# Four-layer graph network with attention and expert blocks on 256 nodes

A Trainium2 kernel in raw Bass, and a series of changes to it. Each change is traced through the code, then its result is given.

`build` records instructions in the queues `V`, `S`, `G`, `T` and `L`. `do` returns a token of semaphore and count, and `emit` puts a `wait_ge` in front of each instruction whose tokens that queue has not yet waited for. Node features stay in `x3`, weights come by DMA into the four `ring` slots and row vectors into the three `rows` slots, and scratch tensors are column ranges of `WK`. Matrix products and transposes go to eight PSUM banks that `bank()` deals out in rotation, and `b.free` holds the tokens of the reads that must end before the tensor engine writes a bank again. Each layer mixes nodes through edge counts or attention (`gat` for three of the graph steps' forms) and then applies a feed-forward or expert step that adds to `x3`.

## The inputs

The reference program's inputs, by name, type and shape:

~~~text
x: float32 [256, 768]
src: int32 [4096]
dst: int32 [4096]
edge_type_3: int32 [4096]
L0_gnn_query_embs: float32 [8, 64, 768]
L0_gnn_W_rel1: float32 [3, 768, 768]
L0_gnn_W_root1: float32 [768, 768]
L0_gnn_b1: float32 [768]
L0_gnn_W_rel2: float32 [3, 768, 768]
L0_gnn_W_root2: float32 [768, 768]
L0_gnn_b2: float32 [768]
L0_gnn_Wg: float32 [768, 1536]
L0_gnn_bg: float32 [768]
L0_gnn_Wq: float32 [768, 1536]
L0_gnn_bq: float32 [768]
L0_ffn_g1: float32 [768]
L0_ffn_b1: float32 [768]
L0_ffn_g2: float32 [768]
L0_ffn_b2: float32 [768]
L0_ffn_Wr: float32 [768]
L0_ffn_br: float32 []
L0_ffn_Wq: float32 [768, 768]
L0_ffn_bq: float32 [768]
L0_ffn_Wk: float32 [768, 768]
L0_ffn_bk: float32 [768]
L0_ffn_Wv: float32 [768, 768]
L0_ffn_bv: float32 [768]
L0_ffn_Wo: float32 [768, 768]
L0_ffn_bo: float32 [768]
L0_ffn_Wm: float32 [768, 768]
L0_ffn_bm: float32 [768]
L0_ffn_W1: float32 [768, 384]
L0_ffn_bf1: float32 [384]
L0_ffn_W2: float32 [384, 768]
L0_ffn_bf2: float32 [768]
L1_gnn_W1: float32 [768, 1024]
L1_gnn_a_src1: float32 [4, 256]
L1_gnn_a_dst1: float32 [4, 256]
L1_gnn_b1: float32 [1024]
L1_gnn_g1: float32 [1024]
L1_gnn_be1: float32 [1024]
L1_gnn_Wr1: float32 [768, 1024]
L1_gnn_br1: float32 [1024]
L1_gnn_W2: float32 [1024, 768]
L1_gnn_a_src2: float32 [1, 768]
L1_gnn_a_dst2: float32 [1, 768]
L1_gnn_b2: float32 [768]
L1_gnn_g2: float32 [768]
L1_gnn_be2: float32 [768]
L1_gnn_Wr2: float32 [1024, 768]
L1_gnn_br2: float32 [768]
L1_ffn_Wr: float32 [8, 768]
L1_ffn_Wi: float32 [8, 384, 768]
L1_ffn_bi: float32 [8, 384]
L1_ffn_Wo: float32 [8, 768, 384]
L1_ffn_bo: float32 [8, 768]
L2_gnn_W1: float32 [1024, 768]
L2_gnn_att_src1: float32 [8, 128]
L2_gnn_att_dst1: float32 [8, 128]
L2_gnn_b1: float32 [1024]
L2_gnn_W2: float32 [768, 1024]
L2_gnn_att_src2: float32 [1, 768]
L2_gnn_att_dst2: float32 [1, 768]
L2_gnn_b2: float32 [768]
L2_ffn_gate_w: float32 [8, 768]
L2_ffn_gate_b: float32 [8]
L2_ffn_W1: float32 [8, 768, 768]
L2_ffn_B1: float32 [8, 768]
L2_ffn_W3: float32 [8, 768, 768]
L2_ffn_B3: float32 [8, 768]
L2_ffn_W2: float32 [8, 384, 768]
L2_ffn_B2: float32 [8, 768]
L2_ffn_Ws1: float32 [768, 768]
L2_ffn_Bs1: float32 [768]
L2_ffn_Ws3: float32 [768, 768]
L2_ffn_Bs3: float32 [768]
L2_ffn_Ws2: float32 [384, 768]
L2_ffn_Bs2: float32 [768]
L3_gnn_W: float32 [64, 64]
L3_gnn_attn_l: float32 [1, 12, 64]
L3_gnn_attn_r: float32 [1, 12, 64]
L3_gnn_W_res: float32 [64, 64]
L3_ffn_W_qkv: float32 [2304, 768]
L3_ffn_b_qkv: float32 [2304]
L3_ffn_W_gate: float32 [8, 768]
L3_ffn_b_gate: float32 [8]
L3_ffn_A: float32 [8, 16, 768]
L3_ffn_B_lora: float32 [8, 2304, 16]
L3_ffn_W_proj: float32 [768, 768]
L3_ffn_b_proj: float32 [768]
~~~

## The kernel

This version passes the check below. Parts that the changes do not touch are left out, as marked.

~~~python
from contextlib import ExitStack
import concourse.bass as bass
from concourse import mybir
P = 128
F32 = mybir.dt.float32
BF16 = mybir.dt.bfloat16
I32 = mybir.dt.int32
ALU = mybir.AluOpType
ACT = mybir.ActivationFunctionType
AX = mybir.AxisListType
N = 256
D = 768
KT = 6
NSLOT = 4
SLOT = 4608
NROW = 3
BIG = -1.0e30
NEDGE_T = 32
COLS = {}
def _cols():
    at = 0
    for name, n in [
# ... lines 23 to 34 left out
NCOL = _cols()
class Queue:
    def __init__(self, sem):
        self.sem, self.count, self.items = sem, 0, []
    def do(self, fn, *after):
        self.count += 1
        self.items.append((after, fn, self.sem, 1))
        return (self.sem, self.count)
    def quiet(self, fn, *after):
        self.items.append((after, fn, None, 0))
    def dma(self, fn, sem, *after):
        self.items.append((after, fn, sem, 16))
    def emit(self, eng):
        seen = {}
        for after, fn, sem, inc in self.items:
            for s, v in after:
                if seen.get(id(s), 0) < v:
                    eng.wait_ge(s, v)
                    seen[id(s)] = v
            ins = fn(eng)
            if sem is not None:
                ins.then_inc(sem, inc)
class Bank:
    def __init__(self, t):
        self.t, self.free = t, ()
class Slot:
    def __init__(self, ap, sem):
        self.ap, self.sem, self.loads, self.free = ap, sem, 0, ()
def build(nc, dr, out, dbg=None):
    ctx = ExitStack()
    with ctx:
        def sb(name, n, dt=F32):
            return ctx.enter_context(nc.sbuf_tensor(name, [P, n], dt))
        def newsem(name):
            return ctx.enter_context(nc.semaphore(name))
        banks = [Bank(ctx.enter_context(nc.psum_tensor(f"ps{i}", [P, 512], F32))) for i in range(8)]
        ring = [Slot(sb(f"w{i}", SLOT), newsem(f"s_w{i}")) for i in range(NSLOT)]
        rows = [Slot(sb(f"r{i}", 1024), newsem(f"s_r{i}")) for i in range(NROW)]
        X = sb("X", 1536)
        XN = sb("XN", 1536)
# ... lines 75 to 77 left out
        NM = sb("NM", 512)
# ... lines 79 to 81 left out
        SM = sb("SM", 3072)
        WK = sb("WK", 18432)
        s_v, s_s, s_g, s_t = newsem("s_v"), newsem("s_s"), newsem("s_g"), newsem("s_t")
        s_x, s_c, s_e, s_q, s_out, s_dbg = (newsem(n) for n in ("s_x", "s_c", "s_e", "s_q", "s_out", "s_dbg"))
        V, S, G, T, L = Queue(s_v), Queue(s_s), Queue(s_g), Queue(s_t), Queue(None)
# ... lines 87 to 89 left out
        XT = XTt[:, :].rearrange("p (k n) -> p k n", k=KT)
        AhT = AhTt[:, :].rearrange("p (r k n) -> p r k n", r=3, k=2)
        Cn3, NM3, C13, NM13 = (t[:, :].rearrange("p (m s) -> p m s", m=2) for t in (Cn, NM, C1, NM1))
        def col(name, i=0, n=None):
            a, w = COLS[name]
            return cp[:, a + i:a + i + (w - i if n is None else n)]
        ident = col("ident")
        sm_at = [0]
        def small(n):
            a = sm_at[0]
            sm_at[0] += n
            assert sm_at[0] <= 3072
            return SM[:, a:a + n]
        def wk(_at, **kw):
            n = 1
            for v in kw.values():
                n *= v
            names = list(kw)
            v = WK[:, _at:_at + n]
            if len(names) == 1:
                return v
            return v.rearrange("p (%s) -> p %s" % (" ".join(names), " ".join(names)),
                               **{k: kw[k] for k in names[:-1]})
        turn = [0, 0]
        def load(name, width, index=None):
            s = ring[turn[0] % NSLOT]
            turn[0] += 1
            src = dr[name] if index is None else dr[name][index]
            L.dma(lambda e, s=s, src=src: e.dma_start(s.ap[:, 0:width], src), s.sem, *s.free)
            s.loads += 1
            s.tok = (s.sem, 16 * s.loads)
            return s
        def wv(s, a, kt, n):
            return s.ap[:, a:a + kt * n].rearrange("p (k n) -> p k n", k=kt)
        def load_row(name, width, parts=None):
            s = rows[turn[1] % NROW]
            turn[1] += 1
            if parts is None:
                L.dma(lambda e, s=s: e.dma_start(s.ap[:, 0:width], dr[name].partition_broadcast(P)), s.sem, *s.free)
            else:
                L.dma(lambda e, s=s: e.dma_start(s.ap[0:parts, 0:width], dr[name]), s.sem, *s.free)
            s.loads += 1
            s.tok = (s.sem, 16 * s.loads)
            return s
        bt = [0]
        def bank():
            b = banks[bt[0] % 8]
            bt[0] += 1
            return b
        def mm(b, o, pairs, after, first=True, last=True):
            n = len(pairs)
            tok = None
            for i, (l, r) in enumerate(pairs):
                a = tuple(after) + tuple(b.free) if i == 0 else ()
                fn = lambda e, l=l, r=r, st=(i == 0 and first), sp=(i == n - 1 and last): e.matmul(
                    o, l, r, start=st, stop=sp, skip_group_check=not (first and last))
                if i == n - 1:
                    tok = T.do(fn, *a)
                else:
                    T.quiet(fn, *a)
            return tok
        def tr(b, o, i, after):
            n = i.shape[0]
            return T.do(lambda e: e.transpose(o, i, ident[0:n, 0:n]), *after, *b.free)
        ev = [0]
        def copy(o, i, *after):
            ev[0] += 1
            if ev[0] % 2:
                return S.do(lambda e: e.activation(o, i, ACT.Copy), *after)
            return V.do(lambda e: e.tensor_copy(o, i), *after)
        def act(o, i, f, *after, bias=0.0, scale=1.0, accum=None):
            kw = dict(bias=bias, scale=scale)
            if accum is not None:
                kw["accum_out"] = accum
            return S.do(lambda e: e.activation(o, i, f, **kw), *after)
        def tt(o, a, b, op, *after, q=None):
            return (q or V).do(lambda e: e.tensor_tensor(o, a, b, op), *after)
        def ts(o, a, s1, s2, op0, op1, *after, q=None):
            if op1 is None:
                return (q or V).do(lambda e: e.tensor_scalar(o, a, s1, None, op0), *after)
            return (q or V).do(lambda e: e.tensor_scalar(o, a, s1, s2, op0, op1), *after)
        def stt(o, a, s, b, op0, op1, *after):
            return V.do(lambda e: e.scalar_tensor_tensor(out=o, in0=a, scalar=s, in1=b, op0=op0, op1=op1), *after)
        def red(o, a, op, *after, negate=None):
            if negate:
                return V.do(lambda e: e.tensor_reduce(o, a, AX.X, op, negate=True), *after)
            return V.do(lambda e: e.tensor_reduce(o, a, AX.X, op), *after)
        def ln(src, dst, F, after, dst_free=()):
            half = F // 2
            ag = small(4).rearrange("p (m a) -> p m a", m=2)
            rs = small(2)
            for m in range(2):
                st = small(12)
                for c in range(2):
                    t = V.do(lambda e, m=m, c=c, st=st: e.bn_stats(
                        st[:, 6 * c:6 * c + 6], src[:, m, c * half:(c + 1) * half]), *after)
                t = V.do(lambda e, st=st, m=m: e.bn_aggr(ag[:, m, :], st), t)
            t = ts(rs, ag[:, :, 1], 1e-5, None, ALU.add, None, t)
            t = act(rs, rs, ACT.Sqrt, t)
            t = V.do(lambda e: e.reciprocal(rs, rs), t)
            return [V.do(lambda e, m=m: e.tensor_scalar(
                dst[:, m, 0:F], src[:, m, 0:F], ag[:, m, 0:1], rs[:, m:m + 1], ALU.subtract, ALU.mult), t, *dst_free)
                for m in range(2)]
        def to_T(src, kt, dst, after, evac=None, dst_free=()):
            toks = []
            for k in range(0, kt, 2):
                b = bank()
                for h in range(2):
                    for m in range(2):
                        t = tr(b, b.t[:, h * 256 + m * P:h * 256 + (m + 1) * P], src[:, m, (k + h) * P:(k + h + 1) * P],
                               after)
                if evac is not None:
                    r = [evac(k + h, b.t[:, h * 256:h * 256 + 256], t) for h in range(2)]
                    b.free = tuple(r)
                    toks += r
                else:
                    t = copy(dst[:, k:k + 2, :], b.t[:, :].rearrange("p (k n) -> p k n", k=2), t, *dst_free)
                    b.free = (t,)
                    toks += [t, t]
            return toks
        def lin_node(lhs, after, w, wtok, n, evac, extra=None):
            toks, t = [], None
            for m in range(2):
                for c0 in range(0, n, 512):
                    c1 = min(n, c0 + 512)
                    b = bank()
                    o = b.t[:, 0:c1 - c0]
                    pairs = [(l[:, m * P:(m + 1) * P], r[:, c0:c1]) for l, r in zip(lhs, w)]
                    if extra is not None:
                        pairs.append(extra(m, c0, c1))
                    t = mm(b, o, pairs, tuple(after) + tuple(wtok))
                    r = evac(m, c0, c1, o, t)
                    b.free = (r,)
                    toks.append(r)
            return toks, t
        def lin_T(w, f, rhs, after, n=256):
            b = bank()
            o = b.t[:, 0:n]
            t = mm(b, o, [(l[:, f * P:(f + 1) * P], r) for l, r in zip(w, rhs)], after)
            return b, o, t
        def tiles(v, k):
            return [v[:, i, :] for i in range(k)]
        S.dma(lambda e: e.dma_start(cp[:, :], dr["cols"]), s_c)
        ctok = (s_c, 16)
        S.dma(lambda e: e.dma_start(x3, dr["x"].rearrange("(m p) f -> p m f", p=P)), s_x)
        ei = wk(16640, a=96).bitcast(I32)
        S.dma(lambda e: e.dma_start(ei, dr["edges"]), s_e)
        qT = wk(0, k=6, n=512)
# ... lines 238 to 242 left out
        NB = 4
        oh = [wk(14592 + 512 * i, a=512).bitcast(BF16) for i in range(NB)]
        acc = [bank() for _ in range(6)]
        ufree = [()] * NB
        iota = col("iota")
        for c in range(NEDGE_T):
            u = oh[c % NB]
            t1 = ts(u[:, 0:256], iota[:, 0:256], ef[:, c:c + 1], None, ALU.is_equal, None, et, ctok, *ufree[c % NB])
            t2 = ts(u[:, 256:1024], iota, dcode[:, c:c + 1], None, ALU.is_equal, None, et, ctok, *ufree[c % NB])
            for j in range(6):
                fn = lambda e, j=j, u=u, c=c: e.matmul(
                    acc[j].t[:, 0:256], u[:, 256 + j * P:256 + (j + 1) * P], u[:, 0:256],
                    start=(c == 0), stop=(c == NEDGE_T - 1))
                if j == 5:
                    t = T.do(fn, t1, t2)
                else:
                    T.quiet(fn, t1, t2)
            ufree[c % NB] = (t,)
        Cr = wk(13056, r=3, m=2, n=256)
        cnt = small(6)
        crt = []
        for j in range(6):
            r, m = divmod(j, 2)
            a = copy(Cr[:, r, m, :], acc[j].t[:, 0:256], t)
            acc[j].free = (a,)
            crt.append(a)
        a = red(cnt, wk(13056, j=6, n=256), ALU.add, *crt)
        a = tt(Cn3, Cr[:, 0, :, :], Cr[:, 1, :, :], ALU.add, *crt)
        ctot = tt(Cn3, Cn3, Cr[:, 2, :, :], ALU.add, a)
        a = ts(cnt, cnt, 1.0, None, ALU.max, None, ctot)
        a = V.do(lambda e: e.reciprocal(cnt, cnt), a)
        Cj = wk(13056, j=6, n=256)
        a = tt(Cj, Cj, cnt.unsqueeze(2).broadcast_to((P, 6, 256)), ALU.mult, a)
        aht = []
        for r in range(3):
            b = bank()
            for k in range(2):
                for m in range(2):
                    t = tr(b, b.t[:, k * 256 + m * P:k * 256 + (m + 1) * P], Cr[:, r, m, k * P:(k + 1) * P], (a,))
            t = copy(AhT[:, r, :, :], b.t[:, :].rearrange("p (k n) -> p k n", k=2), t)
            b.free = (t,)
            aht.append(t)
        nmt = ts(NM[:, :], Cn[:, :], 0.0, BIG, ALU.is_equal, ALU.mult, ctot)
        t = V.do(lambda e: e.tensor_copy(C1[:, :], Cn[:, :]), ctot)
        for m in range(2):
# ... lines 288 to 306 left out
        TB = [wk(12288 + 2048 * i, n=32, l=64) for i in range(3)]
        def rgcn(hN, hNt, hTin, hTt, rel, root, bcol, out_free):
# ... lines 309 to 322 left out
            for i in range(4):
                w = load(root, SLOT) if i == 0 else load(rel, SLOT, i - 1)
                W = wv(w, 0, 6, 768)
# ... lines 326 to 355 left out
        def gate(ht):
# ... lines 357 to 366 left out
            for f in range(6):
                for bb in range(8):
                    i = tbi[0] % 3
                    tbi[0] += 1
                    B = TB[i]
# ... lines 372 to 422 left out
        dbg_after = []
        def snapshot(toks):
            if dbg is None:
                return []
            i = ndbg[0]
            ndbg[0] += 1
            L.dma(lambda e: e.dma_start(dbg[i].rearrange("(m p) f -> p m f", p=P), x3), s_dbg, *toks)
            return [(s_dbg, 16 * ndbg[0])]
        xt = list(xt) + snapshot(xt)
        def attention(qTv, kTv, vv, after, E0, ctx_out):
# ... lines 433 to 437 left out
            def scores(h):
# ... lines 439 to 447 left out
                E = Eb[h % 3]
# ... lines 449 to 456 left out
            def turn_p(h):
                b = bank()
                E = Eb[h % 3]
                for k in range(2):
                    for m in range(2):
                        t = tr(b, b.t[:, k * 256 + m * P:k * 256 + (m + 1) * P], E[:, m, k * P:(k + 1) * P],
                               (st[h],))
                efree[h % 3] = (t,)
                t = copy(Pb[h % 3], b.t[:, :].rearrange("p (k n) -> p k n", k=2), t, *pfree[h % 3])
                b.free = (t,)
                st[h] = t
# ... lines 468 to 489 left out
        HN = wk(0, m=2, f=768)
# ... lines 491 to 574 left out
        lt = ln(hx, xn3, D, ot)
        nt = to_T(xn3, KT, nT, [*lt, t], evac=lambda k, p, t: act(
            nT[:, k, :], p, ACT.Identity, t, bias=col("f0b2", k, 1), scale=col("f0g2", k, 1)))
        w = load("f0W12", SLOT)
# ... lines 579 to 582 left out
        for f in range(3):
            b, o, t = lin_T(w1, f, tiles(nT, 6), [w.tok, *nt])
            r = act(gT[:, f, :], o, ACT.Gelu, t, bias=col("f0bf1", f, 1))
            b.free = (r,)
            gt.append(r)
# ... lines 588 to 595 left out
        def head_dots(xl, H, C, row_s, row_d, after, tmp):
            res = []
            t = None
            for row in (row_s, row_d):
                a = small(2 * H).rearrange("p (m h) -> p m h", m=2)
                for m in range(2):
                    x4 = xl[:, m, :].rearrange("p (h c) -> p h c", h=H)
                    r4 = row.ap[:, 0:H * C].rearrange("p (h c) -> p h c", h=H)
                    t4 = tmp[:, 0:H * C].rearrange("p (h c) -> p h c", h=H)
                    t = tt(t4, x4, r4, ALU.mult, *after, row.tok, *([t] if t else []))
                    t = red(a[:, m, :], t4, ALU.add, t)
                row.free = (t,)
                res.append((a, t))
            return res
        def gat(H, C, xl, xlt, row_s, row_d, Cm, NMm, cmt, E0, o_evac, free=()):
            tmp = WK[:, E0:E0 + 3072]
            (asr, ast), (ads, adt) = head_dots(xl, H, C, row_s, row_d, [*xlt, *free], tmp)
            E = [wk(E0 + m * H * 256, h=H, n=256) for m in range(2)]
            PT = [wk(E0 + 2 * H * 256 + 512 * i, k=2, n=256) for i in range(3)]
            et = [None, None]
            for h0 in range(0, H, 2):
                h1 = min(H, h0 + 2)
                b = bank()
                for h in range(h0, h1):
                    for k in range(2):
                        t = tr(b, b.t[:, (h - h0) * 256 + k * P:(h - h0) * 256 + (k + 1) * P],
                               asr[:, k, h:h + 1].broadcast_to((P, P)), (ast, adt))
                pv = b.t[:, 0:(h1 - h0) * 256].rearrange("p (h n) -> p h n", n=256)
                for m in range(2):
                    et[m] = tt(E[m][:, h0:h1, :], pv,
                               ads[:, m, h0:h1].unsqueeze(2).broadcast_to((P, h1 - h0, 256)), ALU.add, t, adt)
                b.free = (et[1],)
            dens = []
            for m in range(2):
                Ef = WK[:, E0 + m * H * 256:E0 + (m + 1) * H * 256]
                t = stt(Ef, Ef, 0.2, Ef, ALU.mult, ALU.max, et[m])
                t = tt(E[m], E[m], NMm[:, m, :].unsqueeze(1).broadcast_to((P, H, 256)), ALU.add, t, *cmt)
                mx, den = small(H), small(H)
                t = red(mx, E[m], ALU.max, t)
                t = tt(E[m], E[m], mx.unsqueeze(2).broadcast_to((P, H, 256)), ALU.subtract, t)
                t = act(Ef, Ef, ACT.Exp, t)
                t = tt(E[m], E[m], Cm[:, m, :].unsqueeze(1).broadcast_to((P, H, 256)), ALU.mult, t)
                et[m] = t
                t = red(den, E[m], ALU.add, t)
                t = ts(den, den, 1e-16, None, ALU.add, None, t)
                t = V.do(lambda e, den=den: e.reciprocal(den, den), t)
                dens.append((den, t))
            pfree = [()] * 3
            pt = {}
            per = max(1, min(4, 512 // C))
            toks = []
            hold = {}
            def turn_p(h):
                b = bank()
                for k in range(2):
                    for m in range(2):
                        t = tr(b, b.t[:, k * 256 + m * P:k * 256 + (m + 1) * P], E[m][:, h, k * P:(k + 1) * P],
                               (et[m],))
                t = copy(PT[h % 3], b.t[:, :].rearrange("p (k n) -> p k n", k=2), t, *pfree[h % 3])
                b.free = (t,)
                pt[h] = t
            def agg(h):
                Pt = PT[h % 3]
                for m in range(2):
                    for c0 in range(0, C, 512):
                        c1 = min(C, c0 + 512)
                        j = h % per
                        if j == 0:
                            hold[m] = bank()
                        b = hold[m]
                        t = mm(b, b.t[:, j * C:j * C + c1 - c0],
                               [(Pt[:, k, m * P:(m + 1) * P], xl[:, k, h * C + c0:h * C + c1]) for k in range(2)],
                               [pt[h], *xlt])
                        if j == per - 1 or h == H - 1:
                            den, dt = dens[m]
                            r = o_evac(m, h - j, h + 1, c0, c1, b.t[:, 0:j * C + c1 - c0], den, (t, dt))
                            b.free = (r,)
                            toks.append(r)
                pfree[h % 3] = (t,)
            for h in range(H + 1):
                if h < H:
                    turn_p(h)
                if h >= 1:
                    agg(h - 1)
            return toks, t
        def scale_evac(dst, C):
            def f(m, h0, h1, c0, c1, p, den, toks):
                if c1 - c0 < C:
                    return V.do(lambda e: e.tensor_scalar(dst[:, m, c0:c1], p, den[:, h0:h0 + 1], None, ALU.mult),
                                *toks)
                n = h1 - h0
                return tt(dst[:, m, h0 * C:h1 * C].rearrange("p (h c) -> p h c", h=n),
                          p.rearrange("p (h c) -> p h c", h=n),
                          den[:, h0:h1].unsqueeze(2).broadcast_to((P, n, C)), ALU.mult, *toks)
            return f
        def bcast2(row, n):
            return row.ap[:, 0:n].unsqueeze(1).broadcast_to((P, 2, n))
# ... lines 693 to 696 left out
        for c in range(2):
            w = load("g1W1", 3072, c)
            a, t = lin_node(tiles(XT, 6), xtt, tiles(wv(w, 0, 6, 512), 6), [w.tok], 512,
                            lambda m, c0, c1, p, t, c=c: copy(xl[:, m, c * 512:(c + 1) * 512], p, t))
            w.free = (t,)
            xlt += a
        rT = wk(2048, k=8, n=256)
        rt = []
        for c in range(2):
            w = load("g1Wr1", 3072, c)
            wt = tiles(wv(w, 0, 6, 512), 6)
            for f in range(4):
                b, o, t = lin_T(wt, f, tiles(XT, 6), [w.tok, *xtt])
                r = act(rT[:, c * 4 + f, :], o, ACT.Identity, t, bias=col("g1br1", c * 4 + f, 1))
                b.free = (r,)
                rt.append(r)
            w.free = (t,)
        rs, rd = load_row("g1as1", 1024), load_row("g1ad1", 1024)
        o1 = wk(4096, m=2, f=1024)
        ot, t = gat(4, 256, xl, xlt, rs, rd, C13, NM13, [c1t], 6144, scale_evac(o1, 256))
        rb = load_row("g1b1", 1024)
        t = tt(o1, o1, bcast2(rb, 1024), ALU.add, *ot, rb.tok)
        rb.free = (t,)
        lt = ln(o1, o1, 1024, [t])
        h1T = wk(0, k=8, n=256)
        nt = to_T(o1, 8, h1T, lt, evac=lambda k, p, t: act(
            h1T[:, k, :], p, ACT.Relu, t, *ot, bias=col("g1be1", k, 1), scale=col("g1g1", k, 1)))
        h1t = tt(h1T, h1T, rT, ALU.add, *nt, *rt)
# ... lines 725 to 769 left out
        def gate_logits(wname, xT, xtt):
            b = bank()
            wvw = col(wname).rearrange("p (k e) -> p k e", k=6)
            for m in range(2):
                t = mm(b, b.t[:, 8 * m:8 * m + 8],
                       [(xT[:, k, m * P:(m + 1) * P], wvw[:, k, :]) for k in range(6)], xtt)
            return b, b.t[:, 0:16].rearrange("p (m e) -> p m e", m=2), t
        def softmax8(z, t):
            mx, sm = small(2), small(2)
            t = red(mx, z, ALU.max, t)
            t = tt(z, z, mx.unsqueeze(2).broadcast_to((P, 2, 8)), ALU.subtract, t)
            t = act(z, z, ACT.Exp, t)
            return sm, t
        def norm8(z, w, sm, t):
            t = red(sm, w, ALU.add, t)
            t = V.do(lambda e: e.reciprocal(sm, sm), t)
            return tt(z, z, sm.unsqueeze(2).broadcast_to((P, 2, 8)), ALU.mult, t)
        def comb_T(comb, n, t, at):
            b = bank()
            for m in range(2):
                t2 = mm(b, b.t[0:n, m * P:(m + 1) * P], [(comb[:, m, :], ident)], [t])
            o = wk(at, n=256)
            r = V.do(lambda e: e.tensor_copy(o[0:n, :], b.t[0:n, 0:256]), t2)
            b.free = (r,)
            return o, r
# ... lines 795 to 818 left out
        def down(w, w2, gv, gt, comb, e, gi):
            idx = [0]
            def evac(m, c0, c1, p, t):
                i = idx[0]
                idx[0] += 1
                xv = x3[:, m, c0:c1]
                xt[i] = stt(xv, p, comb[:, m, e:e + 1], xv, ALU.mult, ALU.add, t, xt[i], cbt) if comb is not None \
                    else tt(xv, xv, p, ALU.add, t, xt[i])
                return xt[i]
            _, t = lin_node(tiles(gv, 3), gt, w2, [w.tok], 768, evac)
            gfree[gi] = (t,)
            w.free = (t,)
# ... lines 831 to 891 left out
        keep, t = top2(gs, 4, t)
        t = ts(keep, keep, 1.0, -BIG, ALU.subtract, ALU.mult, t)
        for m in range(2):
            t = tt(sg[:, m, :].rearrange("p (g a) -> p g a", a=2), sg[:, m, :].rearrange("p (g a) -> p g a", a=2),
                   keep[:, m, :].unsqueeze(2).broadcast_to((P, 4, 2)), ALU.add, t)
        sel, t = top2(sg, 8, t)
        comb9 = small(18).rearrange("p (m e) -> p m e", m=2)
        t = V.do(lambda e: e.memset(comb9[:, :, 8:9], 1.0), t)
        cbt = tt(comb9[:, :, 0:8], sc, sel, ALU.mult, t)
# ... lines 901 to 903 left out
        for m in range(2):
            for ci, (c0, c1) in enumerate(((0, 512), (512, 768))):
                b = bank()
                t = mm(b, b.t[:, 0:c1 - c0], [(cT[0:9, m * P:(m + 1) * P], rb.ap[0:9, c0:c1])], [cTt, rb.tok])
                xt[2 * m + ci] = tt(x3[:, m, c0:c1], x3[:, m, c0:c1], b.t[:, 0:c1 - c0], ALU.add, t, *lt)
# ... lines 909 to 916 left out
        for e in range(9):
            i = e % 2
            n1, n3 = ("f2Ws1", "f2Ws3") if e == 8 else ("f2W1", "f2W3")
            wa = load(n1, SLOT, None if e == 8 else e)
            wb = load(n3, SLOT, None if e == 8 else e)
            wta, wtb = tiles(wv(wa, 0, 6, 768), 6), tiles(wv(wb, 0, 6, 768), 6)
            b1 = (lambda f: col("f2Bs1", f, 1)) if e == 8 else (lambda f, e=e: col("f2B1", e * 6 + f, 1))
            b3 = (lambda f: col("f2Bs3", f, 1)) if e == 8 else (lambda f, e=e: col("f2B3", e * 6 + f, 1))
            H = hb[i]
            r1 = []
            for f in range(6):
                b, o, t = lin_T(wta, f, tiles(XT, 6), [wa.tok, *xtt])
                r = act(H[:, f, :], o, ACT.Identity, t, *hfree[i], bias=b1(f))
                b.free = (r,)
                r1.append(r)
# ... lines 932 to 941 left out
            hg, hl, sg_, gv = H[:, 0:3, :], H[:, 3:6, :], sb2[i], gb2[i]
            t = ts(hg, hg, 7.0, None, ALU.min, None, *r3)
            t1 = act(sg_, hg, ACT.Sigmoid, t, *hfree[i], scale=1.702)
            t = ts(hl, hl, 7.0, -7.0, ALU.min, ALU.max, *r3)
            t = V.do(lambda e_, hl=hl, hg=hg: e_.scalar_tensor_tensor(
                out=hl, in0=hl, scalar=1.0, in1=hg, op0=ALU.add, op1=ALU.mult), t, t1)
            t = tt(gv, hl, sg_, ALU.mult, t, t1, *gfree[i])
            hfree[i] = (t,)
            wc = load("f2Ws2" if e == 8 else "f2W2", 2304, None if e == 8 else e)
            pend.append((wc, tiles(wv(wc, 0, 3, 768), 3), gv, [t], comb9 if e < 8 else None, e, i))
        down(*pend.pop())
        xt = list(xt) + snapshot(xt)
        lt = ln(x3, xn3, D, xt)
        xtt = to_T(xn3, KT, XT, lt)
        ft = wk(0, m=2, f=768)
        res = wk(1536, m=2, f=768)
        BD = col("g3BD")
        ftt = []
        rtt = []
        for m in range(2):
            for k in range(6):
                if k % 2 == 0:
                    b = bank()
                h = (k % 2) * 256
                t = mm(b, b.t[:, h:h + 256], [(XT[:, k, m * P:(m + 1) * P], BD)], [*xtt, ctok])
                if k % 2:
                    pv = b.t[:, :].rearrange("p (k a n) -> p k a n", k=2, a=2)
                    c0 = (k - 1) * P
                    fo = ft[:, m, c0:c0 + 256].rearrange("p (k n) -> p k n", k=2)
                    ro = res[:, m, c0:c0 + 256].rearrange("p (k n) -> p k n", k=2)
                    t1 = act(fo, pv[:, :, 0, :], ACT.Copy, t, *xt[:4])
                    t2 = V.do(lambda e, ro=ro, pv=pv: e.tensor_copy(ro, pv[:, :, 1, :]), t, t1, *xt[:4])
                    b.free = (t1, t2)
                    ftt.append(t1)
                    rtt.append(t2)
        rs, rd = load_row("g3al", 768), load_row("g3ar", 768)
        o1 = wk(3072, m=2, f=768)
        ot, t = gat(12, 64, ft, ftt, rs, rd, Cn3, NM3, [nmt], 4608, scale_evac(o1, 64))
        t = tt(o1, o1, res, ALU.add, *ot, *rtt)
        t = ts(o1, o1, 0.0, None, ALU.max, None, t)
        t = tt(x3, x3, o1, ALU.add, t)
        xt = [t] + snapshot([t])
        lt = ln(x3, xn3, D, xt)
        xtt = to_T(xn3, KT, XT, lt)
        b, z, t = gate_logits("f3gw", XT, xtt)
        pr = small(16).rearrange("p (m e) -> p m e", m=2)
        t = tt(pr, z, col("f3gb").unsqueeze(1).broadcast_to((P, 2, 8)), ALU.add, t)
        b.free = (t,)
        sm, t = softmax8(pr, t)
        t = norm8(pr, pr, sm, t)
        sel, t = top2(pr, 8, t)
        t = tt(pr, pr, sel, ALU.mult, t)
        t = ts(pr, pr, 2.0, None, ALU.mult, None, t)
        wl = load("f3lora", 3072)
        A6 = tiles(wv(wl, 0, 6, 128), 6)
        ad = wk(0, m=2, f=128)
        adt = []
        for m in range(2):
            b = bank()
            t2 = mm(b, b.t[:, 0:P], [(XT[:, k, m * P:(m + 1) * P], A6[k]) for k in range(6)], [*xtt, wl.tok])
            r = tt(ad[:, m, :].rearrange("p (n r) -> p n r", n=8),
                   b.t[:, 0:P].rearrange("p (n r) -> p n r", n=8),
                   pr[:, m, :].unsqueeze(2).broadcast_to((P, 8, 16)), ALU.mult, t2, t)
            b.free = (r,)
            adt.append(r)
        adT = wk(256, n=256)
        b = bank()
        for m in range(2):
            t2 = tr(b, b.t[:, m * P:(m + 1) * P], ad[:, m, :], (adt[m],))
        adTt = V.do(lambda e, b=b: e.tensor_copy(adT, b.t[:, 0:256]), t2)
        b.free = (adTt,)
        LB = wl.ap[:, 768:3072]
        qA, kA = wk(512, k=6, n=256), wk(2048, k=6, n=256)
        vA = wk(3584, m=2, f=768)
        qk = []
        for j, (dst, bc) in enumerate(((qA, "f3bq"), (kA, "f3bk"))):
            w = load("f3Wqkv", SLOT, j)
            wt = tiles(wv(w, 0, 6, 768), 6) + [LB[:, j * 768:(j + 1) * 768]]
            for f in range(6):
                b, o, t = lin_T(wt, f, tiles(XT, 6) + [adT], [w.tok, *xtt, adTt])
                r = act(dst[:, f, :], o, ACT.Identity, t, bias=col(bc, f, 1))
                b.free = (r,)
                qk.append(r)
# ... lines 1025 to 1027 left out
        vt, t = lin_node(tiles(XT, 6) + [adT], [*xtt, adTt], tiles(wv(w, 0, 6, 768), 6) + [LB[:, 1536:2304]],
                         [w.tok], 768,
                         lambda m, c0, c1, p, t: tt(vA[:, m, c0:c1], p, rb.ap[:, c0:c1], ALU.add, t, rb.tok))
        w.free, wl.free, rb.free = (t,), (t,), tuple(vt)
        ct = wk(5120, k=6, n=256)
        ctt = attention(qA, kA, vA, [*qk, *vt], 6656, lambda k, p, t: copy(ct[:, k, :], p, t))
        w = load("f3Wp", SLOT)
        rb = load_row("f3bp", 768)
# ... lines 1036 to 1045 left out
        def _(e):
            L.emit(e)
        @block.scalar
        def _(e):
            S.emit(e)
        @block.vector
        def _(e):
            V.emit(e)
        @block.gpsimd
        def _(e):
            G.emit(e)
        @block.tensor
        def _(e):
            T.emit(e)
def _lay(i):
    import numpy as np
    def W(w):
        k, n = w.shape
        return w.reshape(k // P, P, n).transpose(1, 0, 2).reshape(P, -1)
    def C(v):
        return np.asarray(v).reshape(-1, P).T
    def wide(v):
        v = np.asarray(v).reshape(-1)
        return np.broadcast_to(v, (P, v.size))
    a = {}
    i = {k: np.asarray(v) for k, v in i.items()}
    a["x"] = i["x"]
    a["edges"] = np.concatenate([i[k].reshape(P, NEDGE_T) for k in ("src", "dst", "edge_type_3")], 1)
    a["queries"] = W(i["L0_gnn_query_embs"].reshape(512, D).T)
    for n in ("1", "2"):
        a["Wrel" + n] = np.stack([W(w) for w in i["L0_gnn_W_rel" + n]])
        a["Wroot" + n] = W(i["L0_gnn_W_root" + n])
    a["Wgh"], a["Wgq"] = W(i["L0_gnn_Wg"][:, :D].T), W(i["L0_gnn_Wg"][:, D:].T)
    a["Wqh"], a["Wqq"] = W(i["L0_gnn_Wq"][:, :D].T), W(i["L0_gnn_Wq"][:, D:].T)
    for n in "qkvom":
        a["f0W" + n] = W(i["L0_ffn_W" + n])
    a["f0W12"] = np.concatenate([W(i["L0_ffn_W1"]), W(i["L0_ffn_W2"])], 1)
    a["f0bv"], a["f0bf2"] = i["L0_ffn_bv"], i["L0_ffn_bf2"]
    a["f0bom"] = np.stack([i["L0_ffn_bo"], i["L0_ffn_bm"]])
    for n in ("W1", "Wr1"):
        a["g1" + n] = np.stack([W(i["L1_gnn_" + n][:, c * 512:(c + 1) * 512]) for c in range(2)])
    for n in ("W2", "Wr2"):
        a["g1" + n] = np.stack([W(i["L1_gnn_" + n][c * 512:(c + 1) * 512]) for c in range(2)])
    for n, m in (("as1", "a_src1"), ("ad1", "a_dst1"), ("as2", "a_src2"), ("ad2", "a_dst2"), ("b1", "b1"),
                 ("b2", "b2"), ("g2", "g2"), ("be2", "be2"), ("br2", "br2")):
        a["g1" + n] = i["L1_gnn_" + m].reshape(-1)
    a["f1W"] = np.stack([np.concatenate([W(p.T), W(q.T)], 1) for p, q in zip(i["L1_ffn_Wi"], i["L1_ffn_Wo"])])
    a["f1bo"] = i["L1_ffn_bo"]
    a["g2W1"] = np.stack([W(i["L2_gnn_W1"].T[:, c * 512:(c + 1) * 512]) for c in range(2)])
    a["g2W2"] = np.stack([W(i["L2_gnn_W2"].T[c * 512:(c + 1) * 512]) for c in range(2)])
    for n, m in (("as1", "att_src1"), ("ad1", "att_dst1"), ("as2", "att_src2"), ("ad2", "att_dst2"),
                 ("b1", "b1"), ("b2", "b2")):
        a["g2" + n] = i["L2_gnn_" + m].reshape(-1)
    def eo(w):
        return np.concatenate([w[..., ::2], w[..., 1::2]], -1)
    a["f2W1"] = np.stack([W(eo(w)) for w in i["L2_ffn_W1"]])
    a["f2W3"] = np.stack([W(eo(w)) for w in i["L2_ffn_W3"]])
    a["f2W2"] = np.stack([W(w) for w in i["L2_ffn_W2"]])
    a["f2Ws1"], a["f2Ws3"] = W(eo(i["L2_ffn_Ws1"])), W(eo(i["L2_ffn_Ws3"]))
    a["f2Ws2"] = W(i["L2_ffn_Ws2"])
    a["f2B2"] = np.concatenate([i["L2_ffn_B2"], i["L2_ffn_Bs2"][None]])
    a["g3al"], a["g3ar"] = i["L3_gnn_attn_l"].reshape(-1), i["L3_gnn_attn_r"].reshape(-1)
    a["f3lora"] = np.concatenate([W(i["L3_ffn_A"].reshape(128, D).T),
                                  i["L3_ffn_B_lora"].transpose(0, 2, 1).reshape(128, 3 * D)], 1)
    a["f3Wqkv"] = np.stack([W(i["L3_ffn_W_qkv"][c * D:(c + 1) * D].T) for c in range(3)])
    a["f3bv"], a["f3bp"] = i["L3_ffn_b_qkv"][2 * D:], i["L3_ffn_b_proj"]
    a["f3Wp"] = W(i["L3_ffn_W_proj"].T)
    BD = np.zeros((P, 256), np.float32)
    for s in range(2):
        BD[s * 64:(s + 1) * 64, s * 64:(s + 1) * 64] = i["L3_gnn_W"].T
        BD[s * 64:(s + 1) * 64, 128 + s * 64:128 + (s + 1) * 64] = i["L3_gnn_W_res"].T
    c = {
        "g0b1": C(i["L0_gnn_b1"]), "g0b2": C(i["L0_gnn_b2"]), "g0bg": C(i["L0_gnn_bg"]), "g0bq": C(i["L0_gnn_bq"]),
        "f0g1": C(i["L0_ffn_g1"]), "f0b1": C(i["L0_ffn_b1"]), "f0g2": C(i["L0_ffn_g2"]), "f0b2": C(i["L0_ffn_b2"]),
        "f0Wr": C(i["L0_ffn_Wr"]), "f0bq": C(i["L0_ffn_bq"]), "f0bk": C(i["L0_ffn_bk"]),
        "f0bf1": C(i["L0_ffn_bf1"]), "f0br": wide(i["L0_ffn_br"]),
        "g1g1": C(i["L1_gnn_g1"]), "g1be1": C(i["L1_gnn_be1"]), "g1br1": C(i["L1_gnn_br1"]),
        "f1bi": C(i["L1_ffn_bi"]), "f1Wr": W(i["L1_ffn_Wr"].T),
        "f2gw": W(i["L2_ffn_gate_w"].T), "f2gb": wide(i["L2_ffn_gate_b"]),
        "f2B1": C(eo(i["L2_ffn_B1"])), "f2B3": C(eo(i["L2_ffn_B3"])),
        "f2Bs1": C(eo(i["L2_ffn_Bs1"])), "f2Bs3": C(eo(i["L2_ffn_Bs3"])),
        "g3BD": BD, "f3bq": C(i["L3_ffn_b_qkv"][:D]), "f3bk": C(i["L3_ffn_b_qkv"][D:2 * D]),
        "f3gw": W(i["L3_ffn_W_gate"].T), "f3gb": wide(i["L3_ffn_b_gate"]),
        "ident": np.eye(P, dtype=np.float32), "iota": wide(np.arange(768, dtype=np.float32)),
        "pidx": np.arange(256, dtype=np.float32).reshape(2, P).T,
        "lt8": wide(np.tril(np.ones((8, 8), np.float32), -1)),
    }
    a["cols"] = np.concatenate([c[n] for n in COLS], 1).astype(np.float32)
    assert a["cols"].shape == (P, NCOL)
    return {k: np.ascontiguousarray(v) for k, v in a.items()}
DEBUG = True
def kernel(**inputs):
    import concourse.bacc as _bacc
    from concourse.bass_utils import run_bass_kernel_spmd as _run
    nc = _bacc.Bacc("TRN2", target_bir_lowering=False, num_devices=1)
    arrays = _lay(inputs)
    dr = {k: nc.dram_tensor(k + "_in", v.shape, mybir.dt.from_np(v.dtype), kind="ExternalInput").ap()
          for k, v in arrays.items()}
    out = nc.dram_tensor("out", (N, D), F32, kind="ExternalOutput").ap()
    dbg = nc.dram_tensor("dbg", (8, N, D), F32, kind="ExternalOutput").ap() if DEBUG else None
    build(nc, dr, out, dbg)
    r = _run(nc, [{k + "_in": v for k, v in arrays.items()}], core_ids=[0])
    return r.results[0]["out"]
~~~

## The check

Each version is built for the chip and then run in the instruction-level simulator with its race detector on. The run must end, and the outputs must be finite and agree with the reference within bounds. A version can fail by a data race (a PSUM bank conflict among them), a semaphore race, a deadlock, NaN or inf, wrong values, a read of memory that it has not written, or a refusal by the build. The simulator fills memory that was never written with NaN and refuses most reads of bytes that still belong to an earlier tile.

## Change 1, to the kernel above

~~~diff
--- before.py
+++ after.py
@@ -192,18 +192,21 @@
                 for m in range(2)]
         def to_T(src, kt, dst, after, evac=None, dst_free=()):
             toks = []
-            for k in range(0, kt, 2):
-                b = bank()
-                for h in range(2):
-                    for m in range(2):
-                        t = tr(b, b.t[:, h * 256 + m * P:h * 256 + (m + 1) * P], src[:, m, (k + h) * P:(k + h + 1) * P],
-                               after)
+            for k in range(kt):
+                if k % 2 == 0:
+                    b = bank()
+                h = (k % 2) * 256
+                for m in range(2):
+                    t = tr(b, b.t[:, h + m * P:h + (m + 1) * P], src[:, m, k * P:(k + 1) * P], after)
                 if evac is not None:
-                    r = [evac(k + h, b.t[:, h * 256:h * 256 + 256], t) for h in range(2)]
-                    b.free = tuple(r)
-                    toks += r
-                else:
-                    t = copy(dst[:, k:k + 2, :], b.t[:, :].rearrange("p (k n) -> p k n", k=2), t, *dst_free)
+                    toks.append(evac(k, b.t[:, h:h + 256], t))
+                    b.free = (toks[-1],) if k % 2 == 0 else (toks[-2], toks[-1])
+                    if k % 2 == 0:
+                        b.hold, b.free = b.free, ()
+                    else:
+                        b.free = tuple(b.hold) + (toks[-1],)
+                elif k % 2:
+                    t = copy(dst[:, k - 1:k + 1, :], b.t[:, :].rearrange("p (k n) -> p k n", k=2), t, *dst_free)
                     b.free = (t,)
                     toks += [t, t]
             return toks
@@ -642,7 +645,7 @@
                 dens.append((den, t))
             pfree = [()] * 3
             pt = {}
-            per = max(1, min(4, 512 // C))
+            per = max(1, 512 // C)
             toks = []
             hold = {}
             def turn_p(h):
@@ -970,7 +973,7 @@
                     fo = ft[:, m, c0:c0 + 256].rearrange("p (k n) -> p k n", k=2)
                     ro = res[:, m, c0:c0 + 256].rearrange("p (k n) -> p k n", k=2)
                     t1 = act(fo, pv[:, :, 0, :], ACT.Copy, t, *xt[:4])
-                    t2 = V.do(lambda e, ro=ro, pv=pv: e.tensor_copy(ro, pv[:, :, 1, :]), t, t1, *xt[:4])
+                    t2 = V.do(lambda e, ro=ro, pv=pv: e.tensor_copy(ro, pv[:, :, 1, :]), t, *xt[:4])
                     b.free = (t1, t2)
                     ftt.append(t1)
                     rtt.append(t2)
~~~

The change evacuates each half bank in `to_T` after its own two transposes, lifts the cap of four on `per` in `gat`, and drops `t1` from the waits of the copy into `ro`. Two things are to be checked: whether `to_T` keeps transposes into a bank's second half apart from `evac` on its first, and whether `bank()` reissues no bank in `hold` before `o_evac` reads it.

For an even `k`, the new `to_T` issues two transposes into columns 0–255 and gives the second one's token `t` to `evac`, for instance an activation on `b.t[:, h:h + 256]`. Then `b.hold, b.free = b.free, ()` empties `b.free`. The next two transposes, with `h` = 256, go to columns 256–511 of the same bank and wait only for `after`, which the queue has already met. The tensor engine writes past `t` while the scalar engine, released by `t`, reads, both on 128 partitions. The Trainium skill's page "PSUM — Partial Sum Buffer" forbids two engines in one bank and quadrant at once, disjoint columns included. This is a collision.

In `gat` with C = 64, `per` is 8. After `agg(0)` takes two banks for `hold`, `turn_p(2)` to `turn_p(7)` take the other six, so `turn_p(8)` gets `hold[0]` before `agg(7)` evacuates it. That is a second fault. Dropping `t1` is a third, as scalar and vector reads of one bank lose their order. Both stand after layer 0's `to_T` calls with `evac`, so the collision in `to_T` is met first.

Verdict: it fails with a data race.

Result: the version failed with a data race.

~~~text
PsumBankConflict: PSUM bank conflict (core 0): Activation READ(ps2) and the earlier PE WRITE(ps2) both use PSUM bank 2, partitions 0-31, and nothing orders them: the earlier instruction is PE instruction #856 and engine Activation is only synchronized with PE instructions through #854. Two engines may not access one 2048-byte PSUM bank within the same 32-partition quadrant at the same time, reads included and whether or not their bytes overlap (here partitions 0-127 on PE and 0-127 on Activation): the bank is one single-ported RAM per partition and the hardware does not arbitrate. On trn2 the NEFF runs to completion and NRT reports TRAINIUM_NC_ERROR_TYPE_PSUM_COLLISION (NRT_EXEC_COMPLETED_WITH_ERR, code 1004), a colliding read can return corrupted data and a colliding Activation or DVE write is mostly dropped; measured for every pairing of a PE write, an Activation read or write and a DVE read or write in one block, clean across quadrants and across banks. Order the two with a semaphore wait, or put them on different banks. (neuron-cc's scheduler fences such pairs, in a pass concourse does not run; Tile serializes the accesses to each PSUM bank.)
[cut]
~~~

## Change 2, to the kernel above

~~~diff
--- before.py
+++ after.py
@@ -642,7 +642,7 @@
                 dens.append((den, t))
             pfree = [()] * 3
             pt = {}
-            per = max(1, min(4, 512 // C))
+            per = max(1, 512 // C)
             toks = []
             hold = {}
             def turn_p(h):
~~~

The change removes the cap of four from `per` in `gat`, so that a bank collects the outputs of `512 // C` heads before `o_evac` is called. Two things are to be checked: whether the later `mm` calls with `start` set leave the earlier heads' columns of that bank intact, and whether `turn_p` is never given a bank in `hold` before `o_evac` has read it.

For `gat(12, 64, ...)` the quotient `512 // C` is 8, so head `j` of a group writes columns 64j to 64j + 63 of `hold[m]`. Each `mm` is a group of two matmuls that ends before the next head's `start`. A `start` clears the written-bits of the bank, not its data, and the next head overwrites only its own 64 columns. Earlier heads' sums survive the later `mm` calls.

`bank()` deals eight banks in rotation. Counting from `turn_p(0)`: it takes 0, `turn_p(1)` takes 1, `agg(0)` takes 2 and 3 as `hold[0]` and `hold[1]`, `turn_p(2)` to `turn_p(5)` take 4 to 7, `turn_p(6)` takes 0 and `turn_p(7)` takes 1. At `h` = 8 the loop calls `turn_p(8)` before `agg(7)`, and it gets bank 2.

That bank's `b.free` still dates from its previous use, so nothing holds the four transposes, which fill all 512 columns. `agg(7)` waits for their copy, writes only columns 448–511, and lets `o_evac` read 0–511. For `m` = 0, heads 0 to 6 in rows 0–127 receive head 8's transposed weights: ordered, finite and wrong.

Verdict: it gives wrong values.

Result: the version gave wrong values.

~~~text
output 0 (256, 768): relative error 5.537e-02 (under 2e-2 is asked for); farthest at (90, 276): -18.93573570251465 for 26.339569091796875
~~~

## Change 3, to the kernel above

~~~diff
--- before.py
+++ after.py
@@ -176,34 +176,43 @@
             return V.do(lambda e: e.tensor_reduce(o, a, AX.X, op), *after)
         def ln(src, dst, F, after, dst_free=()):
             half = F // 2
-            ag = small(4).rearrange("p (m a) -> p m a", m=2)
-            rs = small(2)
+            toks = []
             for m in range(2):
-                st = small(12)
+                st, ag = small(12), small(2)
+                hv, y, z = small(1), small(1), small(1)
                 for c in range(2):
                     t = V.do(lambda e, m=m, c=c, st=st: e.bn_stats(
-                        st[:, 6 * c:6 * c + 6], src[:, m, c * half:(c + 1) * half]), *after)
-                t = V.do(lambda e, st=st, m=m: e.bn_aggr(ag[:, m, :], st), t)
-            t = ts(rs, ag[:, :, 1], 1e-5, None, ALU.add, None, t)
-            t = act(rs, rs, ACT.Sqrt, t)
-            t = V.do(lambda e: e.reciprocal(rs, rs), t)
-            return [V.do(lambda e, m=m: e.tensor_scalar(
-                dst[:, m, 0:F], src[:, m, 0:F], ag[:, m, 0:1], rs[:, m:m + 1], ALU.subtract, ALU.mult), t, *dst_free)
-                for m in range(2)]
+                        st[:, 6 * c:6 * c + 6], src[:, m, c * half:(c + 1) * half]), *per_tile(after, m))
+                t = V.do(lambda e, st=st, ag=ag: e.bn_aggr(ag, st), t)
+                t = ts(hv, ag[:, 1:2], 1e-5, None, ALU.add, None, t)
+                t = ts(z.bitcast(I32), hv.bitcast(I32), 1, None, ALU.arith_shift_right, None, t)
+                t = ts(y.bitcast(I32), z.bitcast(I32), -1.0, float(0x5f3759df), ALU.mult, ALU.add, t)
+                t = ts(hv, hv, -0.5, None, ALU.mult, None, t)
+                for _ in range(4):
+                    t = ts(z, y, y, hv, ALU.mult, ALU.mult, t)
+                    t = ts(y, z, 1.5, y, ALU.add, ALU.mult, t)
+                toks.append(V.do(lambda e, m=m, ag=ag, y=y: e.tensor_scalar(
+                    dst[:, m, 0:F], src[:, m, 0:F], ag[:, 0:1], y, ALU.subtract, ALU.mult), t, *dst_free))
+            return toks
+        def per_tile(after, m):
+            return after[m] if isinstance(after, tuple) else after
         def to_T(src, kt, dst, after, evac=None, dst_free=()):
+            bs = [bank() for _ in range(kt // 2)]
+            for m in range(2):
+                for k in range(kt):
+                    b, h = bs[k // 2], (k % 2) * 256
+                    t = tr(b, b.t[:, h + m * P:h + (m + 1) * P], src[:, m, k * P:(k + 1) * P], per_tile(after, m))
+                    if m and k % 2:
+                        b.tok = t
             toks = []
             for k in range(0, kt, 2):
-                b = bank()
-                for h in range(2):
-                    for m in range(2):
-                        t = tr(b, b.t[:, h * 256 + m * P:h * 256 + (m + 1) * P], src[:, m, (k + h) * P:(k + h + 1) * P],
-                               after)
+                b = bs[k // 2]
                 if evac is not None:
-                    r = [evac(k + h, b.t[:, h * 256:h * 256 + 256], t) for h in range(2)]
+                    r = [evac(k + h, b.t[:, h * 256:h * 256 + 256], b.tok) for h in range(2)]
                     b.free = tuple(r)
                     toks += r
                 else:
-                    t = copy(dst[:, k:k + 2, :], b.t[:, :].rearrange("p (k n) -> p k n", k=2), t, *dst_free)
+                    t = copy(dst[:, k:k + 2, :], b.t[:, :].rearrange("p (k n) -> p k n", k=2), b.tok, *dst_free)
                     b.free = (t,)
                     toks += [t, t]
             return toks
~~~

The change makes `ln` work per row tile, with an integer seed and four Newton steps on the vector engine replacing square root and reciprocal, and makes `to_T` transpose tile by tile into banks taken beforehand. Two things are to be checked: whether the int32 operations on `z` and `y` yield a seed from which four steps converge, and whether every `after` given to `per_tile` unpacks into valid tokens.

`hv` is variance plus 1e-5, so its bits are a positive integer, and the shift by 1 halves them into `z`. The next line computes `0x5f3759df - z`. The Trainium skill's page "VectorE: DVE Perf Modes" says that arithmetic is fp32 inside, exact only below 2^24. Here `z` is below 2^30 and the constant below 2^31, so the three roundings cost at most 32 + 64 + 64 = 160 units, under 2^-15 of the float. The seed's own error is about 3.5 %. With `hv` turned into minus half of itself, each step sets `y` to `(1.5 + y*y*hv) * y` and takes an error e to about 1.5e²: 2e-3, 5e-6, then fp32 rounding. Every operation from `bn_aggr` on waits for its predecessor's `t`.

Of the printed calls, all but `ln(hx, xn3, D, ot)`, whose `ot` is set in lines left out, show a list as `after`: `xt`, `[t]`, `lt`, `[*lt, t]`. `ln` returns the list `toks`. `per_tile` therefore returns the whole list, and unpacking it gives tokens.

In `to_T`, `kt` of 6 or 8 takes three or four distinct banks. `b.tok` is set at `m` = 1 and odd `k`, the last transpose into that bank, and matmuls complete in program order, so each bank is full and idle when read.

Verdict: it passes the check.

Result: the version passed the check.

## Change 4, to the kernel above

~~~diff
--- before.py
+++ after.py
@@ -970,7 +970,7 @@
                     fo = ft[:, m, c0:c0 + 256].rearrange("p (k n) -> p k n", k=2)
                     ro = res[:, m, c0:c0 + 256].rearrange("p (k n) -> p k n", k=2)
                     t1 = act(fo, pv[:, :, 0, :], ACT.Copy, t, *xt[:4])
-                    t2 = V.do(lambda e, ro=ro, pv=pv: e.tensor_copy(ro, pv[:, :, 1, :]), t, t1, *xt[:4])
+                    t2 = V.do(lambda e, ro=ro, pv=pv: e.tensor_copy(ro, pv[:, :, 1, :]), t, *xt[:4])
                     b.free = (t1, t2)
                     ftt.append(t1)
                     rtt.append(t2)
~~~

The change drops `t1` from the waits of the vector copy into `ro`, which then waits for the matmul token `t` and `xt[:4]` but not for the scalar copy into `fo`. Two things are to be checked: whether the two engines' reads of the bank `b` are kept from colliding, and whether the writes to `res` follow all earlier accesses of those `WK` columns.

`pv` views the whole of `b.t`, one 2 KiB bank on 128 partitions. The scalar activation into `fo` reads `pv[:, :, 0, :]` and the vector copy into `ro` reads `pv[:, :, 1, :]`. Both now wait for the same things, the matmul token `t` and `xt[:4]`, and the latter come from updates of `x3` on the vector queue. Neither list holds a token of the other read, and `b.free = (t1, t2)` holds back only the next tensor write. From the first pair, `m` = 0 and `k` = 1, both engines are released together. The Trainium skill's page "PSUM — Partial Sum Buffer" counts a scalar read against a vector read of one bank and quadrant as a collision, even on disjoint columns.

`res` is `WK` columns 1536–3071. The matmul behind `t` waits for `xtt`, three consecutive `copy` calls that alternate engines, so at least one token is the scalar engine's. That queue is strict FIFO, so its earlier accesses are over. Earlier tensor reads precede `t`, and earlier vector accesses precede the updates of `x3` behind `xt[:4]`, for which the vector copy waits. Against these three queues the writes to `res` are safe; the two reads of the bank race.

Verdict: it fails with a data race.

Result: the version failed with a data race.

~~~text
PsumBankConflict: PSUM bank conflict (core 0): Activation READ(ps2) and the earlier DVE READ(ps2) both use PSUM bank 2, partitions 0-31, and nothing orders them: the earlier instruction is DVE instruction #916 and engine Activation is only synchronized with DVE instructions through #915. Two engines may not access one 2048-byte PSUM bank within the same 32-partition quadrant at the same time, reads included and whether or not their bytes overlap (here partitions 0-127 on DVE and 0-127 on Activation): the bank is one single-ported RAM per partition and the hardware does not arbitrate. On trn2 the NEFF runs to completion and NRT reports TRAINIUM_NC_ERROR_TYPE_PSUM_COLLISION (NRT_EXEC_COMPLETED_WITH_ERR, code 1004), a colliding read can return corrupted data and a colliding Activation or DVE write is mostly dropped; measured for every pairing of a PE write, an Activation read or write and a DVE read or write in one block, clean across quadrants and across banks. Order the two with a semaphore wait, or put them on different banks. (neuron-cc's scheduler fences such pairs, in a pass concourse does not run; Tile serializes the accesses to each PSUM bank.)
[cut]
~~~
